# A change to a kernel

A Trainium2 kernel in raw Bass for eight cores. Each change is traced through the code before it is run; then its result is given, and at the end why.

## The inputs

The reference program's inputs, by name, type and shape, before any split over the cores:

~~~text
x: float32 [64, 64, 256]
ctx_1024: float32 [64, 64, 128]
fside_BxSx2_0: float32 [64, 64, 2]
L0_attn_Wq: float32 [256, 256]
L0_attn_bq: float32 [256]
L0_attn_Wk: float32 [256, 256]
L0_attn_bk: float32 [256]
L0_attn_Wv: float32 [256, 256]
L0_attn_bv: float32 [256]
L0_attn_Wo: float32 [256, 256]
L0_attn_bo: float32 [256]
L0_xattn_Wq: float32 [256, 256]
L0_xattn_Wkv: float32 [128, 512]
L0_xattn_Wout: float32 [256, 256]
L0_xattn_bout: float32 [256]
L0_ffn_w_gate: float32 [1024, 256]
L0_ffn_w_up: float32 [1024, 256]
L0_ffn_w_down: float32 [256, 1024]
~~~

## The kernel

This version passes the check below. Parts that the changes do not touch are left out, as marked.

~~~python
from contextlib import ExitStack
import concourse.bass as bass
from concourse import mybir
F32 = mybir.dt.float32
F32R = mybir.dt.float32r
F16 = mybir.dt.float16
BF16 = mybir.dt.bfloat16
ALU = mybir.AluOpType
ACT = mybir.ActivationFunctionType
AX_X = mybir.AxisListType.X
P = 128
NCORES = 8
SEQ = 64
NSEQ = 64 // NCORES
E = 256
CTX = 128
HID = 1024
TOK = 256
NT = NSEQ * SEQ // TOK
BPT = TOK // SEQ
NP = TOK // P
NG = 8
EC = E // P
ROWS = E // NG
VW = 64
LN_EPS = 1e-5
M_CLAMP = 60000.0
TWO_PI = (6.28125, 0.0019350051879882812, 3.0199159819149963e-07)
INV_TWO_PI = 0.15915494309189535
ROUND = 12582912.0
PI_IN = 3.1415925
HALF_PI = 1.5707963267948966
HPJ = 2
JOBS = HID // P // HPJ
ANGLES = NT * TOK * 8 // P
PACK = {"bqk": 2 * EC, "s_heads": 2, "x_heads": 4, "mask_q": SEQ, "mask_k": SEQ, "ident": P}
ROPE = {"rope_cols": 2, "pos": ANGLES}
def waits_alone(eng):
    eng.nop(nofuse=True)
class Weights:
    def __init__(self, nc, ctx, name, raw, loaded, parts=None, scale={}):
        self.nc, self.raw, self.loaded, self.scale = nc, raw, loaded, scale
        self.hi, self.lo = {}, {}
        for n, w in raw.items():
            if parts is None:
                self.hi[n], self.lo[n] = (ctx.enter_context(nc.sbuf_tensor(f"{name}_{n}_{part}", list(w.shape), F32R))[:]
# ... lines 47 to 51 left out
        self.hi_done = ctx.enter_context(nc.semaphore(f"{name}_high"))
        self.lo_done = {n: ctx.enter_context(nc.semaphore(f"{name}_{n}_low")) for n in raw}
    def __getitem__(self, n):
        return self.hi[n], self.lo[n]
    def split_high(self, act, n, p=0):
        k = self.pieces[n][p]
        act.wait_ge(self.loaded[n], 16)
        self.nc.scalar.activation(self.hi[n][:, k], self.raw[n][:, k], ACT.Copy,
                                  scale=self.scale.get(n, 1.0)).then_inc(self.hi_done, 1)
    def split_low(self, eng, unit, n, p=0):
        k = self.pieces[n][p]
        names = list(self.pieces)
        before = sum(len(self.pieces[m]) for m in names[:names.index(n)])
        eng.wait_ge(self.hi_done, before + p + 1)
        lo, raw, hi = self.lo[n][:, k], self.raw[n][:, k], self.hi[n][:, k].bitcast(F32)
        if n in self.scale:
            unit.scalar_tensor_tensor(lo, raw, self.scale[n], hi, ALU.mult, ALU.subtract).then_inc(self.lo_done[n], 1)
        else:
            unit.tensor_tensor(lo, raw, hi, ALU.subtract).then_inc(self.lo_done[n], 1)
    def wait(self, eng, *names):
        for n in names:
            eng.wait_ge(self.lo_done[n], len(self.pieces[n]))
class Norm:
    def __init__(self, sem):
        self.y = sem("residual_added")
        self.var = sem("variance_step")
        self.rstd = sem("rstd_done")
        self.new = sem("normed")
# ... lines 80 to 84 left out
        self.SPLIT = 3 * ROWS
        self.ROWS_M = self.SPLIT + const_rows
        self.ROWS_X = self.ROWS_M + 1
        self.NX = heads * SEQ // 512
        self.STEPS = NP * self.NX
# ... lines 90 to 95 left out
        self.vproj = sem("v_projected")
# ... lines 97 to 99 left out
        self.kr = [sem(f"k_rows_loaded{t}") for t in range(NT)]
        self.const_rows = sem("const_rows_loaded")
        self.spread = [sem(f"q_spread_{n}") for n in ("act", "dve")]
        self.mscore = sem("max_scores")
        self.mx = sem("maxima")
# ... lines 105 to 113 left out
        self.ahi = sem("attn_high")
# ... lines 115 to 125 left out
            self.rot = sem("rotated")
    def spreads(self, who):
        return (range(self.G - 3), range(max(0, self.G - 3), self.G))[who]
def decoder_layer(nc, a, out):
    with ExitStack() as ctx:
        build(nc, ctx, a, out)
def build(nc, ctx, a, out):
    def sb(name, shape, dt):
        return ctx.enter_context(nc.sbuf_tensor(name, shape, dt))
    def ps(name):
        return ctx.enter_context(nc.psum_tensor(name, [P, 512], F32))
    def sem(name):
        return ctx.enter_context(nc.semaphore(name))
    S = Attention(lambda n: sem(f"s_{n}"), 16, 6, False)
    C = Attention(lambda n: sem(f"x_{n}"), 32, 0, True)
    F = Norm(lambda n: sem(f"f_{n}"))
    Q3 = [sb(f"q3_{t}", [P, 4096], F32) for t in range(NT)]
    PT = [sb(f"probs{r}", [P, 2048], F32) for r in range(NP)]
    K3 = {L: sb(f"{n}_k3", [P, NT, 1024], F32) for L, n in ((S, "s"), (C, "x"))}
# ... lines 145 to 153 left out
    mx = [sb(f"maxima{t}", [P, C.MCOL], F32) for t in range(NT)]
    mT = [sb(f"maxima_t{t}", [C.MCOL, P], F16) for t in range(NT)]
    rec = sb("sums_inv", [P, NP, C.heads // 2, 2], F32)
    On = sb("attn", [P, NP, 2, P], F32)
    aT = [sb(f"attn_t_{part}", [P, NP, 2, P], F32R) for part in ("hi", "lo")]
    stats = sb("stats", [P, NT, NP, 6], F32)
    mv = sb("mean_var", [P, NT, NP, 2], F32)
    rstd = sb("rstd", [P, NT, NP], F32)
    minus_half = sb("minus_half", [P, 1], F32)
    ident_bf = sb("ident_bf", [P, P], BF16)
    mask_q, mask_k = (sb(n, [P, 512], BF16) for n in ("mask_q", "mask_k"))
    biases = sb("biases", [P, 3, E], F32)
    bv_bc, s_bo, x_bo = (biases[:, i] for i in range(3))
    angle = sb("angles", [P, 4, ANGLES], F32)
    pack = sb("small_inputs", [P, sum(PACK.values())], F32)
    rope_pack = sb("rope_inputs", [P, sum(ROPE.values())], F32)
    part = {}
    for buf, widths in ((pack, PACK), (rope_pack, ROPE)):
        at = 0
        for n, width in widths.items():
            part[n] = buf[:, at:at + width]
            at += width
# ... lines 176 to 185 left out
    def chunks(w, k):
        return w.rearrange("p (k n) -> p k n", k=k)
    def cut(buf, at, k, n):
        return buf[:, at:at + k * n].rearrange("p (k n) -> p k n", k=k)
# ... lines 190 to 196 left out
    cw = Weights(nc, ctx, "x", {"wk": cut(late[0], 512, 1, E), "wv": cut(late[0], 768, 1, E),
                                "wq": cut(late[1], 0, EC, E), "wo": cut(late[1], 512, EC, E)},
                 {"wk": s_late[0], "wv": s_late[0], "wq": s_late[1], "wo": s_late[1]})
    fw = Weights(nc, ctx, "f", {"wg": cut(Q3[0], 2048, EC, HID), "wu": cut(Q3[1], 2048, EC, HID),
                                **{f"wd{i}": cut(late[i], 0, HID // P // 2, E) for i in range(2)}}, s_fw)
    W = {S: sw, C: cw}
    psJ = [ps(f"chain{t}") for t in range(NT)]
    psX = [ps(f"scores{i}") for i in range(2)]
    psM = [ps(f"max_scores{i}") for i in range(2)]
    psO = [ps(f"pv{r}") for r in range(NP)]
    s_x = [sem(f"x_loaded{t}") for t in range(NT)]
    s_ctx = sem("ctx_loaded")
    s_tok = sem("tok_loaded")
    s_pack = sem("small_inputs_loaded")
    s_const = sem("biases_loaded")
    s_table = sem("cos_sin_stored")
    s_cs = sem("cos_sin_loaded")
    s_set = sem("minus_half_set")
    s_vset = sem("value_buffers_set")
    s_rope = sem("rope_inputs_loaded")
    s_mask = sem("masks_cast")
    s_first = sem("first_activations")
    s_chi, s_clo = sem("ctx_high"), sem("ctx_low")
    s_angle = sem("angle_step")
    s_sines = sem("cos_sin_made")
# ... lines 222 to 225 left out
    s_store = sem("out_stored")
    def q3(L, t):
        n = NG * BPT * L.G * SEQ
        return Q3[t][:].bitcast(F16)[0:L.ROWS_X, 0:n].rearrange("p (g b q) -> p g b q", g=NG, b=BPT)
    def k3(L, t):
        return K3[L][:, t].bitcast(F16)[0:L.ROWS_X, :].rearrange("p (g n) -> p g n", g=NG)
    def vb(L, t):
        return Vb[t][:, 0:NP * (L.heads * L.VS + VW)].rearrange("p (r n) -> p r n", r=NP)
    def values(L, t, b):
        return vb(L, t)[b * SEQ:(b + 1) * SEQ, :, 0:L.heads * L.VS].rearrange("p r (h w) -> p r h w", w=L.VS)[
            :, :, :, b * (L.d + 1):(b + 1) * (L.d + 1)]
    def po(L, pr):
        return psO[pr][:, 0:L.OW * L.heads // 2].rearrange("p (h w) -> p h w", w=L.OW)[:, :, 0:L.VS].rearrange(
            "p h (b e) -> p h b e", e=L.d + 1)
    def j2(bank):
        return bank[:].rearrange("p (c n) -> p c n", c=2)
    def attn_ps(t, pr):
        return psJ[t][:, bass.ts(pr, 2 * P)].rearrange("p (b r q) -> p b r q", b=2, r=2)
    def before(L, t):
        return (L, t - 1) if t else (S, NT - 1) if L is C else None
# ... lines 246 to 249 left out
    def wait_spread(eng, L, t):
        for who in range(2):
            eng.wait_ge(L.spread[who], (t + 1) * len(L.spreads(who)))
            waits_alone(eng)
    def gate_bank(n):
        return (psM, psX)[n % 2]
    def max_banks(t):
        return psM if t else psM + psX
    def last_product(L, t, pr):
        if L is F and t == NT - 1 and pr:
            return psO[pr][:, 0:E]
        return psJ[t][:, bass.ts(pr, E)]
    block = ctx.enter_context(nc.Block())
    def shift_row(eng, L, t):
        eng.wait_ge(L.mt, t + 1)
        waits_alone(eng)
        eng.dma_start(q3(L, t)[L.ROWS_M:L.ROWS_X], mT[t][0:L.MCOL]).then_inc(L.mrow[t], 16)
    @block.sync
    def _(sp):
        def move_rows(L, t, o):
            for part, done in enumerate((L.hi[o], L.lo[o])):
                sp.wait_ge(done, EC * (t + 1) if L is S else t + 1)
                waits_alone(sp)
                sp.dma_start(scratch[L][t, o, part].rearrange("r g n -> g r n"),
                             part16[o][t][:, part].rearrange("p c n -> p (c n)")).then_inc(L.scr[o][t], 16)
        def load_rows(L, t, o):
            sp.wait_ge(L.scr[o][t], 32)
            waits_alone(sp)
            both, high = (scratch[L][t, o, 0:n].rearrange("a r g n -> (a r) (g n)") for n in (2, 1))
            if o:
                to, done = k3(L, t), L.kr[t]
                sp.dma_start(to[0:ROWS].rearrange("p g n -> p (g n)"), high).then_inc(done, 16)
                sp.dma_start(to[ROWS:3 * ROWS].rearrange("p g n -> p (g n)"), both).then_inc(done, 16)
            else:
                if L is C:
                    wait_spread(sp, S, t)
                to, done = Qr[t][:].rearrange("p g n -> p (g n)"), L.qr[t]
                sp.dma_start(to[0:2 * ROWS], both).then_inc(done, 16)
                sp.dma_start(to[2 * ROWS:3 * ROWS], high).then_inc(done, 16)
        def store(t):
            for pr in range(NP):
                sp.wait_ge(F.new, NP * t + pr + 1)
                waits_alone(sp)
                sp.dma_start(x_out[t][:, pr], res[t][:, pr]).then_inc(s_store, 16)
        def load_late(i):
            sp.dma_start(late[i], a["late_w"][i]).then_inc(s_late[i], 16)
        def load_ffn(n):
            sp.dma_start(fw.raw[n], chunks(a[f"f_{n}"], EC)).then_inc(s_fw[n], 16)
        def load_ffn_down(i):
            if i:
                cw.wait(sp, "wq", "wo")
            else:
                sw.wait(sp, "wo")
                cw.wait(sp, "wk", "wv")
            waits_alone(sp)
            n = HID // P // 2
            sp.dma_start(fw.raw[f"wd{i}"], chunks(a["f_wd"], HID // P)[:, i * n:(i + 1) * n]).then_inc(s_fw[f"wd{i}"], 16)
        def load_x(t):
            sp.dma_start(x_raw[t], chunks(a["x_T"][t], EC)).then_inc(s_x[t], 16)
        load_x(0)
        sp.dma_start(s_raw["wq"], chunks(a["s_wq"], EC)).then_inc(s_w["wq"], 16)
        sp.dma_start(pack[:], a["small"]).then_inc(s_pack, 16)
        sp.dma_start(s_raw["wk"], chunks(a["s_wk"], EC)).then_inc(s_w["wk"], 16)
        load_x(1)
        sp.dma_start(s_raw["wv"], chunks(a["s_wv"], EC)).then_inc(s_w["wv"], 16)
        sp.dma_start(biases[:], a["biases"]).then_inc(s_const, 16)
        sp.dma_start(K3[C][:, :, 0:TOK], a["ctx_T"].rearrange("p (t n) -> p t n", t=NT)).then_inc(s_ctx, 16)
        load_late(0)
        move_rows(S, 0, 0)
        move_rows(S, 0, 1)
        load_rows(S, 0, 0)
        move_rows(S, 1, 0)
        load_rows(S, 0, 1)
        move_rows(S, 1, 1)
        load_rows(S, 1, 0)
        load_rows(S, 1, 1)
        sp.dma_start(stream[:].rearrange("p t r e -> p (t r) e"), chunks(a["x_tok"], NT * NP))\
            .then_inc(s_tok, 16)
        sp.wait_ge(S.mt, 1)
        waits_alone(sp)
        load_late(1)
        load_ffn("wg")
        load_ffn("wu")
        move_rows(C, 0, 1)
        shift_row(sp, S, 1)
        load_rows(C, 0, 1)
        move_rows(C, 1, 1)
        load_rows(C, 1, 1)
        for i in range(2):
            load_ffn_down(i)
        for t in range(NT):
            move_rows(C, t, 0)
            load_rows(C, t, 0)
        shift_row(sp, C, 1)
# ... lines 344 to 347 left out
    def _(pool):
        def store_angles():
            pool.wait_ge(s_sines, 2)
            waits_alone(pool)
            for k in range(2):
                pool.dma_start(table[:, k].rearrange("r (b n) -> b r n", n=ANGLES),
                             angle[:, 2 + k]).then_inc(s_table, 16)
        def load_angles():
            pool.wait_ge(s_table, 32)
            waits_alone(pool)
            pool.dma_start(cs[:].rearrange("p k n -> p (k n)"), table.rearrange("(o c) k n -> o c (k n)", o=1)
                         .to_broadcast([P // 8, 8, 2 * NT * TOK])).then_inc(s_cs, 16)
        def zero_values(L, t):
            if L is C:
                pool.wait_ge(S.pv, NP * (t + 1))
            nc.gpsimd.memset(vb(L, t), 0.0).then_inc(s_vset, 1)
            n = (NT * (L is C) + t) * 3
            pool.wait_ge(s_vset, n + 1)
            for b in range(2):
                nc.gpsimd.memset(values(L, t, b)[:, :, :, L.d:L.d + 1], 1.0).then_inc(s_vset, 1)
                pool.wait_ge(s_vset, n + 2 + b)
        def ctx_input(t):
            pool.wait_ge(s_ctx, 16)
            nc.gpsimd.tensor_copy(cx[t][0][:], ctx_raw[t]).then_inc(s_chi, 1)
            pool.wait_ge(s_chi, t + 1)
            nc.gpsimd.tensor_tensor(cx[t][1][:], ctx_raw[t], cx[t][0][:].bitcast(F32), ALU.subtract).then_inc(s_clo, 1)
        def by_cos(u):
            pool.wait_ge(C.plain, u + 1)
            if u == 0:
                pool.wait_ge(s_cs, 16)
            if u:
                pool.wait_ge(C.rot, u)
            nc.gpsimd.tensor_tensor(rot[:, 2].rearrange("p (c n) -> p c n", c=EC),
                                    rot[:, 0].rearrange("p (c n) -> p c n", c=EC),
                                    cs[:, 0:1, bass.ts(u % NT, TOK)].to_broadcast([P, EC, TOK]),
                                    ALU.mult).then_inc(C.cos, 1)
        def out_bias(L, t):
            if L is S:
                pool.wait_ge(s_tok, 16)
            else:
                pool.wait_ge(C.xtr, t + 1)
            bias = (s_bo if L is S else x_bo).rearrange("p (o n) -> p o n", o=1)
            nc.gpsimd.tensor_tensor(res[t], res[t], bias.to_broadcast([P, NP, E]), ALU.add).then_inc(L.xb, 1)
        def inverse_deviation(L, t, pr):
            pool.wait_ge(L.var, 3 * (NP * t + pr + 1))
            waits_alone(pool)
            nc.gpsimd.tensor_tensor(rstd[:, t, pr:pr + 1], rstd[:, t, pr:pr + 1], minus_half[:],
                                    ALU.pow).then_inc(L.rstd, 1)
        def hidden_low(t, j):
            n = JOBS * t + j
            pool.wait_ge(f_hhi, n + 1)
            nc.gpsimd.tensor_tensor(h_parts[j][1], hid[n % 2].rearrange("p (h n) -> p h n", h=HPJ),
                                    h_parts[j][0].bitcast(F32), ALU.subtract).then_inc(f_hlo, 1)
        nc.gpsimd.memset(minus_half[:], -0.5).then_inc(s_set, 1)
        pool.wait_ge(s_set, 1)
        for t in range(NT):
            zero_values(S, t)
        pool.dma_start(K3[S][S.SPLIT:S.ROWS_X].bitcast(F16), a["s_k_rows"].to_broadcast([7, NT, NG * TOK]))\
            .then_inc(S.const_rows, 16)
        pool.dma_start(q3(S, 0)[S.SPLIT:S.ROWS_M], a["q_rows"]).then_inc(S.const_rows, 16)
        store_angles()
        load_angles()
        for t in range(NT):
            ctx_input(t)
        cw.split_low(pool, nc.gpsimd, "wk")
        pool.wait_ge(S.vproj, NT)
        waits_alone(pool)
        pool.dma_start(q3(S, 1)[S.SPLIT:S.ROWS_M], a["q_rows"]).then_inc(S.const_rows, 16)
        pool.wait_ge(s_clo, NT)
        waits_alone(pool)
        pool.dma_start(K3[C][C.SPLIT:C.ROWS_X].bitcast(F16), a["x_k_rows"].to_broadcast([1, NT, NG * TOK]))\
            .then_inc(C.const_rows, 16)
        by_cos(0)
        cw.split_low(pool, nc.gpsimd, "wv")
        sw.split_low(pool, nc.gpsimd, "wo")
        by_cos(1)
        pool.wait_ge(s_const, 16)
        out_bias(S, 0)
        out_bias(S, 1)
        fw.split_low(pool, nc.gpsimd, "wg", 0)
        fw.split_low(pool, nc.gpsimd, "wg", 1)
        zero_values(C, 0)
        inverse_deviation(S, 0, 0)
        inverse_deviation(S, 0, 1)
        zero_values(C, 1)
        inverse_deviation(S, 1, 0)
        by_cos(2)
        inverse_deviation(S, 1, 1)
        by_cos(3)
        fw.split_low(pool, nc.gpsimd, "wd0")
        fw.split_low(pool, nc.gpsimd, "wd1")
        out_bias(C, 0)
        out_bias(C, 1)
        inverse_deviation(C, 0, 0)
# ... lines 442 to 456 left out
    def _(act):
        def high(t, o):
            act.wait_ge(S.qkproj[o], t + 1)
            bank = (psJ, psM)[o][t]
            for ch in range(EC):
                nc.scalar.activation(part16[o][t][:, 0, ch], bank[:, bass.ts(ch, TOK)], ACT.Identity,
                                     bias=bqk[:, o, ch:ch + 1]).then_inc(S.hi[o], 1)
        def plain(u):
            o, t = 1 - u // NT, u % NT
            act.wait_ge(C.qkproj[o], t + 1)
            if u:
                act.wait_ge(C.swap, u)
                act.wait_ge(C.cos, u)
            bank = (psJ, psO)[o][t]
            nc.scalar.activation(rot[:, 0], bank[:], ACT.Copy, scale=1.0 if o else C.d ** -0.5).then_inc(C.plain, 1)
        def rot_high(u):
            o, t = 1 - u // NT, u % NT
            act.wait_ge(C.rot, u + 1)
            act.wait_ge(S.scr[o][t], 32)
            nc.scalar.activation(part16[o][t][:, 0].rearrange("p c n -> p (c n)"), rot[:, 1],
                                 ACT.Copy).then_inc(C.hi[o], 1)
        def spread_q(L, t):
            act.wait_ge(L.qr[t], 32)
            if L is C:
                act.wait_ge(S.xscore, S.STEPS * (t + 1))
                fw.wait(act, ("wg", "wu")[t])
            for h in L.spreads(0):
                nc.scalar.activation(q3(L, t)[0:L.SPLIT, :, :, bass.ts(h, SEQ)].rearrange("r g b q -> r (g b) q"),
                                     Qr[t][:].rearrange("r g (b q) -> r (g b) q", q=SEQ), ACT.Copy,
                                     scale=head_rows[L][:, h:h + 1]).then_inc(L.spread[0], 1)
        def probs(L, t, k):
            pr, x = divmod(k, L.NX)
            act.wait_ge(L.xscore, t * L.STEPS + k + 1)
            prev = before(L, t)
            if prev:
                act.wait_ge(prev[0].pv, NP * prev[1] + pr + 1)
            if L is C and t == 0 and x == L.NX // 2:
                fw.wait(act, f"wd{pr}")
            nc.scalar.activation(PT[pr][:, bass.ts(x, 512)], psX[k % 2][:], ACT.Exp).then_inc(L.exp, 1)
        def attn_high(L, t, pr):
            act.wait_ge(L.atr, NP * t + pr + 1)
            prev = before(L, t)
            if prev:
                act.wait_ge(prev[0].proj, NP * prev[1] + pr + 1)
            nc.scalar.activation(aT[0][:, pr].rearrange("p r (b q) -> p b r q", b=2), attn_ps(t, pr),
                                 ACT.Copy).then_inc(L.ahi, 1)
        def input_high(tr, done, t):
            act.wait_ge(tr, t + 1)
            nc.scalar.activation(xs[t][0][:], j2(psJ[t]), ACT.Copy).then_inc(done, 1)
        def place_v(t):
            act.wait_ge(C.vproj, t + 1)
            act.wait_ge(s_vset, 3 * (NT + t + 1))
            for b in range(2):
                rows = slice(b * SEQ, (b + 1) * SEQ)
                nc.scalar.activation(values(C, t, b)[:, :, :, 0:C.d],
                                     psM[t][rows, :].rearrange("p (r h e) -> p r h e", r=NP, e=C.d),
                                     ACT.Copy).then_inc(C.vb, 1)
        def gate_tanh(t, j):
            n = JOBS * t + j
            act.wait_ge(f_gate, n + 1)
            if n == 0:
                act.wait_ge(S.xscore, NT * S.STEPS)
            if n > 1:
                act.wait_ge(f_act, n - 1)
            nc.scalar.activation(th[n % 2], gate_bank(n)[0][:], ACT.Tanh, scale=0.5).then_inc(f_tanh, 1)
        def hidden_high(t, j):
            n = JOBS * t + j
            act.wait_ge(f_hid, n + 1)
            if t:
                act.wait_ge(f_down, NP * (n - JOBS + 1))
            elif j == 0:
                act.wait_ge(S.proj, NP * NT)
            nc.scalar.activation(h_parts[j][0], hid[n % 2].rearrange("p (h n) -> p h n", h=HPJ),
                                 ACT.Copy).then_inc(f_hhi, 1)
# ... lines 531 to 533 left out
        act.wait_ge(s_angle, 9)
        nc.scalar.activation(angle[:, 3], angle[:, 0], ACT.Sin, scale=rope_cols[:, 1:2]).then_inc(s_sines, 1)
        nc.scalar.activation(angle[:, 2], angle[:, 2], ACT.Sin).then_inc(s_sines, 1)
        nc.scalar.activation(first_act[:, 1:2], minus_half[:], ACT.Exp).then_inc(s_first, 1)
        act.wait_ge(s_pack, 16)
        high(0, 0)
        high(0, 1)
        high(1, 0)
        high(1, 1)
        cw.split_high(act, "wk")
        cw.split_high(act, "wv")
        sw.split_high(act, "wo")
        plain(0)
        shift_row(act, S, 0)
        plain(1)
        probs(S, 0, 0)
        probs(S, 0, 1)
        rot_high(0)
        probs(S, 0, 2)
        probs(S, 0, 3)
        fw.split_high(act, "wg", 0)
        attn_high(S, 0, 0)
        fw.split_high(act, "wg", 1)
        rot_high(1)
        probs(S, 1, 0)
        probs(S, 1, 1)
        attn_high(S, 0, 1)
        for n in ("wq", "wo"):
            cw.split_high(act, n)
        probs(S, 1, 2)
        probs(S, 1, 3)
        attn_high(S, 1, 0)
        fw.split_high(act, "wu", 0)
        input_high(C.xtr, C.xhi, 0)
        attn_high(S, 1, 1)
        fw.split_high(act, "wu", 1)
        plain(2)
        place_v(0)
        rot_high(2)
        input_high(C.xtr, C.xhi, 1)
        plain(3)
        place_v(1)
# ... lines 576 to 602 left out
    def _(dve):
        def low(t, o):
            dve.wait_ge(S.hi[o], EC * (t + 1))
            bank = (psJ, psM)[o][t]
            for ch in range(EC):
                nc.vector.scalar_tensor_tensor(part16[o][t][:, 1, ch], bank[:, bass.ts(ch, TOK)],
                                               bqk[:, o, ch:ch + 1], part16[o][t][:, 0, ch],
                                               ALU.add, ALU.subtract).then_inc(S.lo[o], 1)
        def swapped(u):
            dve.wait_ge(C.plain, u + 1)
            if u:
                dve.wait_ge(C.lo[1 - (u - 1) // NT], (u - 1) % NT + 1)
            waits_alone(dve)
            nc.vector.stream_shuffle(rot[:, 1], rot[:, 0], [n ^ 1 for n in range(32)]).then_inc(C.swap, 1)
        def by_sin(u):
            dve.wait_ge(C.swap, u + 1)
            if u == 0:
                dve.wait_ge(s_cs, 16)
            nc.vector.tensor_tensor(rot[:, 1].rearrange("p (c n) -> p c n", c=EC),
                                    rot[:, 1].rearrange("p (c n) -> p c n", c=EC),
                                    cs[:, 1:2, bass.ts(u % NT, TOK)].to_broadcast([P, EC, TOK]),
                                    ALU.mult).then_inc(C.sin, 1)
        def rotated(u):
            dve.wait_ge(C.sin, u + 1)
            dve.wait_ge(C.cos, u + 1)
            nc.vector.tensor_tensor(rot[:, 1], rot[:, 1], rot[:, 2], ALU.add).then_inc(C.rot, 1)
        def rot_low(u):
            o, t = 1 - u // NT, u % NT
            dve.wait_ge(C.hi[o], t + 1)
            nc.vector.tensor_tensor(part16[o][t][:, 1].rearrange("p c n -> p (c n)"), rot[:, 1],
                                    part16[o][t][:, 0].rearrange("p c n -> p (c n)"),
                                    ALU.subtract).then_inc(C.lo[o], 1)
        def place_v(t):
            dve.wait_ge(S.vproj, t + 1)
            if t == 0:
                dve.wait_ge(s_vset, 3 * NT)
            for b in range(2):
                rows = slice(b * SEQ, (b + 1) * SEQ)
                bias = bv_bc[rows].rearrange("p (r h e) -> p r h e", r=1, e=S.d)
                nc.vector.tensor_tensor(values(S, t, b)[:, :, :, 0:S.d],
                                        psX[t][rows, :].rearrange("p (r h e) -> p r h e", r=NP, e=S.d),
                                        bias.to_broadcast([SEQ, NP, S.heads, S.d]), ALU.add).then_inc(S.vb, 1)
        def spread_q(L, t):
            dve.wait_ge(L.qr[t], 32)
            if L is C:
                dve.wait_ge(S.xscore, S.STEPS * (t + 1))
                fw.wait(dve, ("wg", "wu")[t])
            for h in L.spreads(1):
                nc.vector.tensor_scalar(q3(L, t)[0:L.SPLIT, :, :, bass.ts(h, SEQ)].rearrange("r g b q -> r (g b) q"),
                                        Qr[t][:].rearrange("r g (b q) -> r (g b) q", q=SEQ),
                                        head_rows[L][:, h:h + 1], None, ALU.mult).then_inc(L.spread[1], 1)
        def maxima(L, t, m):
            dve.wait_ge(L.mscore, t * L.STEPS + m + 1)
            if m == 0 and L is C:
                dve.wait_ge(S.mtr, t + 1)
            nc.vector.tensor_reduce(mx[t][:, bass.ts(m, 8)], max_banks(t)[m % len(max_banks(t))][:].rearrange("p (c k) -> p c k", k=SEQ),
                                    AX_X, ALU.max).then_inc(L.mx, 1)
        def shifts(L, t):
            dve.wait_ge(L.mtr, t + 1)
            if L is C:
                dve.wait_ge(S.mrow[t], 16)
            nc.vector.tensor_scalar(mT[t][0:L.MCOL], psJ[t][0:L.MCOL, 0:P], M_CLAMP, -M_CLAMP,
                                    ALU.min, ALU.max).then_inc(L.mt, 1)
        def normalise(L, t, pr):
            n = NP * t + pr + 1
            dve.wait_ge(L.pv, n)
            o = po(L, pr)
            inv = rec[:, pr, 0:L.heads // 2]
            nc.vector.reciprocal(inv, o[:, :, :, L.d:L.d + 1].rearrange("p h b e -> p h (b e)")).then_inc(L.rec, 1)
            dve.wait_ge(L.rec, n)
            prev = before(L, t)
            if prev:
                dve.wait_ge(prev[0].atr, NP * prev[1] + pr + 1)
            nc.vector.tensor_tensor(
                On[:, pr].rearrange("p b (h e) -> p b h e", e=L.d),
                o[:, :, :, 0:L.d].rearrange("p h b e -> p b h e"),
                inv.rearrange("p h (b e) -> p b h e", e=1).to_broadcast([P, 2, L.heads // 2, L.d]),
                ALU.mult).then_inc(L.on, 1)
        def attn_low(L, t, pr):
            dve.wait_ge(L.ahi, NP * t + pr + 1)
            nc.vector.tensor_tensor(aT[1][:, pr].rearrange("p r (b q) -> p b r q", b=2), attn_ps(t, pr),
                                    aT[0][:, pr].bitcast(F32).rearrange("p r (b q) -> p b r q", b=2),
                                    ALU.subtract).then_inc(L.alo, 1)
        def add_residual(L, t, pr):
            if L is F:
                dve.wait_ge(f_down, NP * JOBS * (t + 1) - (NP - 1 - pr if t == NT - 1 else 0))
            else:
                dve.wait_ge(L.proj, NP * t + pr + 1)
                dve.wait_ge(L.xb, t + 1)
            nc.vector.tensor_tensor(res[t][:, pr], last_product(L, t, pr), res[t][:, pr], ALU.add).then_inc(L.y, 1)
        def pair_sums(L, t, pr):
            dve.wait_ge(L.y, NP * t + pr + 1)
            nc.vector.bn_stats(stats[:, t, pr], res[t][:, pr]).then_inc(L.var, 1)
        def variance(L, t, pr):
            dve.wait_ge(L.var, 3 * (NP * t + pr) + 1)
            waits_alone(dve)
            nc.vector.bn_aggr(mv[:, t, pr], stats[:, t, pr]).then_inc(L.var, 1)
        def plus_eps(L, t, pr):
            dve.wait_ge(L.var, 3 * (NP * t + pr) + 2)
            waits_alone(dve)
            nc.vector.tensor_scalar(rstd[:, t, pr:pr + 1], mv[:, t, pr, 1:2], LN_EPS, None, ALU.add).then_inc(L.var, 1)
        def statistics(L, t, pr):
            pair_sums(L, t, pr)
            variance(L, t, pr)
            plus_eps(L, t, pr)
        def residual(L, t, pr):
            add_residual(L, t, pr)
            statistics(L, t, pr)
        def normed(L, t, pr):
            dve.wait_ge(L.rstd, NP * t + pr + 1)
            waits_alone(dve)
            nc.vector.tensor_scalar(res[t][:, pr], res[t][:, pr], mv[:, t, pr, 0:1], rstd[:, t, pr:pr + 1],
                                    ALU.subtract, ALU.mult).then_inc(L.new, 1)
        def input_low(hi_done, done, t):
            dve.wait_ge(hi_done, t + 1)
            nc.vector.tensor_tensor(xs[t][1][:], j2(psJ[t]), xs[t][0][:].bitcast(F32), ALU.subtract).then_inc(done, 1)
        def gated(t, j):
            n = JOBS * t + j
            dve.wait_ge(f_tanh, n + 1)
            if n > 1:
                dve.wait_ge(f_hlo, n - 1)
            nc.vector.scalar_tensor_tensor(hid[n % 2], th[n % 2], 1.0, gate_bank(n)[0][:],
                                           ALU.add, ALU.mult).then_inc(f_act, 1)
        def hidden(t, j):
            n = JOBS * t + j
            dve.wait_ge(f_up, n + 1)
            dve.wait_ge(f_act, n + 1)
            nc.vector.scalar_tensor_tensor(hid[n % 2], hid[n % 2], 0.5, gate_bank(n)[1][:],
                                           ALU.mult, ALU.mult).then_inc(f_hid, 1)
        def last_hidden_low():
            dve.wait_ge(f_hhi, NT * JOBS)
            nc.vector.tensor_tensor(h_parts[JOBS - 1][1], hid[(NT * JOBS - 1) % 2].rearrange("p (h n) -> p h n", h=HPJ),
                                    h_parts[JOBS - 1][0].bitcast(F32), ALU.subtract).then_inc(f_hlo_last, 1)
# ... lines 736 to 753 left out
        low(0, 0)
        low(0, 1)
        for mask, raw in ((mask_q, "mask_q"), (mask_k, "mask_k")):
            nc.vector.tensor_copy(mask[:].rearrange("p (h n) -> p h n", n=SEQ),
                                  part[raw].rearrange("p (h n) -> p h n", h=1).to_broadcast([P, 512 // SEQ, SEQ]))\
                .then_inc(s_mask, 1)
        nc.vector.tensor_copy(ident_bf[:], ident).then_inc(s_mask, 1)
        low(1, 0)
        low(1, 1)
        dve.wait_ge(s_const, 16)
        place_v(0)
        spread_q(S, 0)
        place_v(1)
        for m in range(S.STEPS):
            maxima(S, 0, m)
        shifts(S, 0)
        spread_q(S, 1)
        swapped(0)
        by_sin(0)
        maxima(S, 1, 0)
        maxima(S, 1, 1)
        rotated(0)
        maxima(S, 1, 2)
        maxima(S, 1, 3)
        shifts(S, 1)
        rot_low(0)
        swapped(1)
        normalise(S, 0, 0)
        by_sin(1)
        attn_low(S, 0, 0)
        rotated(1)
        normalise(S, 0, 1)
        rot_low(1)
        residual(S, 0, 0)
        attn_low(S, 0, 1)
        normed(S, 0, 0)
        for n in ("wq", "wo"):
            cw.split_low(dve, nc.vector, n)
        normalise(S, 1, 0)
        residual(S, 0, 1)
        attn_low(S, 1, 0)
        normed(S, 0, 1)
        normalise(S, 1, 1)
        residual(S, 1, 0)
        input_low(C.xhi, C.xlo, 0)
        attn_low(S, 1, 1)
        normed(S, 1, 0)
        add_residual(S, 1, 1)
        swapped(2)
        pair_sums(S, 1, 1)
        by_sin(2)
# ... lines 805 to 883 left out
    def _(pe):
        def mm3(out, w_hi, w_lo, x_hi, x_lo, first, last, shared=False):
            nc.tensor.matmul(out, w_hi, x_hi, start=first, stop=False, skip_group_check=shared)
            nc.tensor.matmul(out, w_hi, x_lo, start=False, stop=False, skip_group_check=shared)
            return nc.tensor.matmul(out, w_lo, x_hi, start=False, stop=last, skip_group_check=shared)
        def project_raw(t, o):
            w = s_raw["wk" if o else "wq"]
            for ch in range(EC):
                for k in range(EC):
                    last = nc.tensor.matmul((psJ, psM)[o][t][:, bass.ts(ch, TOK)], w[:, k, bass.ts(ch, P)],
                                            x_raw[t][:, k], start=k == 0, stop=k == EC - 1)
            last.then_inc(S.qkproj[o], 1)
        def project_v_raw(t):
            for pr in range(NP):
                for k in range(EC):
                    last = nc.tensor.matmul(psX[t][:, bass.ts(pr, E)], x_raw[t][:, k, bass.ts(pr, P)],
                                            s_raw["wv"][:, k], start=k == 0, stop=k == EC - 1)
            last.then_inc(S.vproj, 1)
        def project(L, t, o):
            w = W[L]["wk" if o else "wq"]
            x_hi, x_lo = cx[t] if L is C and o else xs[t]
            n_k = w[0].shape[1]
            bank = (psJ, psO if L is C else psM)[o][t]
            for ch in range(EC):
                for k in range(n_k):
                    last = mm3(bank[:, bass.ts(ch, TOK)], w[0][:, k, bass.ts(ch, P)], w[1][:, k, bass.ts(ch, P)],
                               x_hi[:, k], x_lo[:, k], k == 0, k == n_k - 1)
            last.then_inc(L.qkproj[o], 1)
        def project_v(L, t):
            if L is C:
                pe.wait_ge(S.mx, S.STEPS * NT)
            w = W[L]["wv"]
            x_hi, x_lo = cx[t] if L is C else xs[t]
            n_k = w[0].shape[1]
            bank = (psM if L is C else psX)[t]
            for pr in range(NP):
                for k in range(n_k):
                    x = bass.ts(pr, P)
                    last = mm3(bank[:, bass.ts(pr, E)], x_hi[:, k, x], x_lo[:, k, x], w[0][:, k], w[1][:, k],
                               k == 0, k == n_k - 1)
            last.then_inc(L.vproj, 1)
        def max_scores(L, t, m):
            banks = max_banks(t)
            if m >= len(banks):
                pe.wait_ge(L.mx, t * L.STEPS + m - len(banks) + 1)
            elif t:
                pe.wait_ge(L.mx, L.STEPS)
            elif L is S and m < 2:
                pe.wait_ge(S.lo[1], EC * (m + 1))
            elif L is S:
                pe.wait_ge(S.vb, 2 * (m - 1))
            elif m < 2:
                pe.wait_ge(C.vb, 2 * (m + 1))
            else:
                pe.wait_ge(S.exp, S.STEPS * NT)
            if m == 0:
                wait_spread(pe, L, t)
                pe.wait_ge(L.kr[t], 32)
                if t == 0:
                    pe.wait_ge(L.const_rows, 48 if L is S else 16)
            q, k, bank = q3(L, t), k3(L, t), banks[m % len(banks)]
            if L is S:
                nc.tensor.matmul(bank[:], ident_bf[:], mask_q[:], start=True, stop=True, skip_group_check=True)
            for i in range(8):
                g, b, h = (m * 8 + i) // (BPT * L.G // 2), (m * 8 + i) // (L.G // 2) % BPT, i % (L.G // 2)
                last = nc.tensor.matmul(bank[:, bass.ts(i, SEQ)], q[0:L.ROWS_M, g, b, bass.ts(h, P)],
                                        k[0:L.ROWS_M, g, i_chunk[b]], start=L is C and i == 0, stop=True,
                                        skip_group_check=True)
            last.then_inc(L.mscore, 1)
        def transpose_maxima(L, t):
            pe.wait_ge(L.mx, L.STEPS * (t + 1))
            waits_alone(pe)
            nc.tensor.transpose(psJ[t][0:L.MCOL, 0:P], mx[t][:, 0:L.MCOL], ident).then_inc(L.mtr, 1)
        def scores(L, t, k):
            pr, x = divmod(k, L.NX)
            if k > 1:
                pe.wait_ge(L.exp, t * L.STEPS + k - 1)
            elif t:
                pe.wait_ge(L.exp, L.STEPS)
            else:
                pe.wait_ge(L.mx, L.STEPS)
            if k == 0:
                pe.wait_ge(L.mrow[t], 16)
            q, keys, bank = q3(L, t), k3(L, t), psX[k % 2]
            if L is S:
                nc.tensor.matmul(bank[:], ident_bf[:], mask_k[:], start=True, stop=True, skip_group_check=True)
            n_g = 8 // L.G
            for b in range(2):
                for n in range(n_g):
                    g, b4 = x * n_g + n, 2 * pr + b
                    last = nc.tensor.matmul(bank[b * SEQ:(b + 1) * SEQ, bass.ts(n, L.G * SEQ)],
                                            keys[:, g, i_chunk[b4]], q[:, g, b4], start=L is C and n == 0, stop=True,
                                            skip_group_check=True)
            last.then_inc(L.xscore, 1)
        def attend(L, t, k):
            pr, x = divmod(k, L.NX)
            if x == 0:
                pe.wait_ge(L.vb, 2 * (t + 1))
                prev = before(L, t)
                if not prev:
                    pe.wait_ge(C.plain, pr + 1)
                else:
                    pe.wait_ge(prev[0].on, NP * prev[1] + pr + 1)
            pe.wait_ge(L.exp, t * L.STEPS + k + 1)
            for h in range(8 * x, 8 * x + 8):
                col = h // 2 * L.OW
                last = nc.tensor.matmul(psO[pr][(h % 2) * SEQ:(h % 2 + 1) * SEQ, col:col + VW],
                                        PT[pr][:, bass.ts(h, SEQ)], vb(L, t)[:, pr, h * L.VS:h * L.VS + VW],
                                        start=True, stop=True, skip_group_check=True)
            if x == L.NX - 1:
                last.then_inc(L.pv, 1)
        def transpose_attn(L, t, pr):
            pe.wait_ge(L.on, NP * t + pr + 1)
            if pr:
                pe.wait_ge(L.y, NP * t + pr)
            for b in range(2):
                last = nc.tensor.transpose(psJ[t][:, bass.ts(2 * pr + b, P)], On[:, pr, b], ident)
            last.then_inc(L.atr, 1)
        def project_out(L, t, pr):
            pe.wait_ge(L.alo, NP * t + pr + 1)
            wo = W[L]["wo"]
            for r in range(2):
                last = mm3(psJ[t][:, bass.ts(pr, E)], aT[0][:, pr, r], aT[1][:, pr, r], wo[0][:, r], wo[1][:, r],
                           r == 0, r == 1)
            last.then_inc(L.proj, 1)
        def transpose_input(L, done, t):
            pe.wait_ge(L.new, NP * (t + 1))
            for r in range(NP):
                for ch in range(EC):
                    last = nc.tensor.transpose(psJ[t][:, ch * TOK + r * P:ch * TOK + (r + 1) * P],
                                               res[t][:, r, bass.ts(ch, P)], ident)
            last.then_inc(done, 1)
        def gate_up(t, j):
# ... lines 1017 to 1019 left out
            if n == 0:
                pe.wait_ge(C.mx, C.STEPS * NT)
            banks = gate_bank(n)
            for which, (w, done) in enumerate(((fw["wg"], f_gate), (fw["wu"], f_up))):
                if n > 1:
                    pe.wait_ge((f_act, f_hid)[which], n - 1)
                elif n:
                    pe.wait_ge(C.exp, C.STEPS * NT)
                for h in range(HPJ):
                    for k in range(EC):
# ... lines 1030 to 1052 left out
        project_raw(0, 0)
        pe.wait_ge(s_w["wk"], 16)
        project_raw(0, 1)
        pe.wait_ge(s_x[1], 16)
        project_raw(1, 0)
        project_raw(1, 1)
        pe.wait_ge(s_w["wv"], 16)
        project_v_raw(0)
        project_v_raw(1)
        cw.wait(pe, "wk")
        for t in range(NT):
            pe.wait_ge(s_clo, t + 1)
            project(C, t, 1)
        pe.wait_ge(s_mask, 3)
        for m in range(S.STEPS):
            max_scores(S, 0, m)
        transpose_maxima(S, 0)
        max_scores(S, 1, 0)
        max_scores(S, 1, 1)
        scores(S, 0, 0)
        scores(S, 0, 1)
        attend(S, 0, 0)
        max_scores(S, 1, 2)
        scores(S, 0, 2)
        max_scores(S, 1, 3)
        attend(S, 0, 1)
        scores(S, 0, 3)
        transpose_maxima(S, 1)
        sw.wait(pe, "wo")
        attend(S, 0, 2)
        transpose_attn(S, 0, 0)
        attend(S, 0, 3)
        scores(S, 1, 0)
        project_out(S, 0, 0)
        scores(S, 1, 1)
        attend(S, 1, 0)
        transpose_attn(S, 0, 1)
        attend(S, 1, 1)
        project_out(S, 0, 1)
        scores(S, 1, 2)
        scores(S, 1, 3)
        cw.wait(pe, "wv")
        project_v(C, 0)
        transpose_attn(S, 1, 0)
# ... lines 1097 to 1101 left out
        transpose_attn(S, 1, 1)
        cw.wait(pe, "wq", "wo")
        pe.wait_ge(C.xlo, 1)
        project(C, 0, 0)
# ... lines 1106 to 1137 left out
        project_out(C, 1, 0)
        fw.wait(pe, *fw.raw)
        for j in range(JOBS):
            gate_up(0, j)
# ... lines 1142 to 1156 left out
def layout(inputs, core):
    import numpy as np
    g = {k: np.asarray(v) for k, v in inputs.items()}
    copy = np.ascontiguousarray
    def rows(b):
        return copy(np.broadcast_to(b, (P, b.shape[0])))
    def out_weights(w, d):
        return copy(w.reshape(E // d // 2, 2, d, E).transpose(1, 0, 2, 3).reshape(E, E))
    def split16(v):
        hi = v.astype(np.float16)
        return hi, (v - hi.astype(np.float64)).astype(np.float16)
    def grouped(w):
        lead = w.shape[:-1]
        return copy(np.moveaxis(w.reshape(*lead, NG // EC, EC, ROWS), -2, -3).reshape(*lead, E))
    def head_rows(d):
        rows_of = np.arange(P) % ROWS // d
        return copy((rows_of[:, None] == np.arange(ROWS // d)).astype(np.float32))
    def by_partition(w):
        return copy(w.reshape(-1, P, w.shape[1]).transpose(1, 0, 2).reshape(P, -1))
    mine = slice(core * NSEQ, (core + 1) * NSEQ)
    x = g["x"][mine].reshape(-1, E)
    pos = g["fside_BxSx2_0"][mine].reshape(-1, 2)
    a = {
        "x_tok": by_partition(x), "x_T": copy(np.stack([by_partition(x[t * TOK:(t + 1) * TOK].T) for t in range(NT)])),
        "ctx_T": copy(g["ctx_1024"][mine].reshape(-1, CTX).T),
        "s_wq": by_partition(grouped(g["L0_attn_Wq"].T)), "s_wk": by_partition(grouped(g["L0_attn_Wk"].T)),
        "s_wv": by_partition(g["L0_attn_Wv"].T),
        "biases": copy(np.stack([rows(g[n]) for n in ("L0_attn_bv", "L0_attn_bo", "L0_xattn_bout")], 1)),
        "f_wg": by_partition(g["L0_ffn_w_gate"].T), "f_wu": by_partition(g["L0_ffn_w_up"].T),
        "f_wd": by_partition(g["L0_ffn_w_down"].T),
    }
    wkv = g["L0_xattn_Wkv"]
    late = [[out_weights(copy(g["L0_attn_Wo"].T), 16), grouped(wkv[:, :E]), wkv[:, E:]],
            [grouped(g["L0_xattn_Wq"]), out_weights(g["L0_xattn_Wout"], 8)]]
    a["late_w"] = copy(np.stack([np.concatenate([w.reshape(-1, P, E).transpose(1, 0, 2).reshape(P, -1) for w in ws], 1)
                                 for ws in late]))
    freqs = (np.float32(10000.0) ** (-np.arange(2, dtype=np.float32) / np.float32(2))).astype(np.float32)
# ... lines 1194 to 1212 left out
    q_rows = np.zeros((6, NG, BPT, 2, SEQ), np.float16)
    q_rows[0:2, :, :, 0] = 1
    q_rows[2:4, :, :, 1] = 1
    q_rows[4] = -hi[:, :, :SEQ][:, None]
    q_rows[5] = -lo[:, :, :SEQ][:, None]
# ... lines 1218 to 1220 left out
def kernel(**inputs):
# ... lines 1222 to 1225 left out
    args = {n: nc.dram_tensor(f"in_{n}", v.shape, mybir.dt.from_np(v.dtype), kind="ExternalInput").ap()
            for n, v in per_core[0].items()}
    for n in "sx":
        args[f"{n}_scratch"] = nc.dram_tensor(f"{n}_split_parts", [NT, 2, 2, ROWS, NG // EC, EC * TOK], F16,
                                              kind="Internal").ap()
    args["table"] = nc.dram_tensor("cos_sin_table", [8, 2, NT * TOK], F32, kind="Internal").ap()
    out = nc.dram_tensor("out", [NSEQ * SEQ, E], F32, kind="ExternalOutput").ap()
# ... lines 1233 to 1237 left out
~~~

## The check

Each version is built for the chip and then run in the instruction-level simulator with its race detector on. The run must end, and the outputs must be finite and agree with the reference within bounds. A version can fail by a data race, a semaphore race, a deadlock, NaN or inf, wrong values, a read of memory that it has not written, or a refusal by the build. The simulator fills memory that was never written with NaN and refuses most reads of bytes that still belong to an earlier tile. The race detector takes semaphore waits and drains, with what follows from them, as order. Queue order serves between TensorE's matmuls and transposes, except in the row-tile case below; on another engine it does not order a compute instruction's write after an earlier compute instruction's read, whatever the distance. It also counts as data races, when nothing orders them, two engines on one PSUM bank and 32-partition quadrant, reads included; two matmuls from different row tiles of one tiling mode into one bank and quadrant; and two Pool instructions in which different Q7 cores both read or both write the same 16 partitions, the cores being counted from each operand's start partition. A wait on an engine's compute instruction covers its earlier compute instructions. Most reads of SBUF or PSUM bytes last written under another tensor's name are refused, padding included.

## Change 1, to the kernel above

~~~diff
--- before.py
+++ after.py
@@ -162,8 +162,10 @@
     minus_half = sb("minus_half", [P, 1], F32)
     ident_bf = sb("ident_bf", [P, P], BF16)
     mask_q, mask_k = (sb(n, [P, 512], BF16) for n in ("mask_q", "mask_k"))
-    biases = sb("biases", [P, 3, E], F32)
-    bv_bc, s_bo, x_bo = (biases[:, i] for i in range(3))
+    value_bias = sb("value_bias", [P, E], F32)
+    bv_bc = value_bias[:]
+    biases = sb("biases", [P, 2, E], F32)
+    s_bo, x_bo = (biases[:, i] for i in range(2))
     angle = sb("angles", [P, 4, ANGLES], F32)
     pack = sb("small_inputs", [P, sum(PACK.values())], F32)
     rope_pack = sb("rope_inputs", [P, sum(ROPE.values())], F32)
@@ -209,6 +211,7 @@
     s_tok = sem("tok_loaded")
     s_pack = sem("small_inputs_loaded")
     s_const = sem("biases_loaded")
+    s_bv = sem("value_bias_loaded")
     s_table = sem("cos_sin_stored")
     s_cs = sem("cos_sin_loaded")
     s_set = sem("minus_half_set")
@@ -312,9 +315,7 @@
         sp.dma_start(s_raw["wk"], chunks(a["s_wk"], EC)).then_inc(s_w["wk"], 16)
         load_x(1)
         sp.dma_start(s_raw["wv"], chunks(a["s_wv"], EC)).then_inc(s_w["wv"], 16)
-        sp.dma_start(biases[:], a["biases"]).then_inc(s_const, 16)
-        sp.dma_start(K3[C][:, :, 0:TOK], a["ctx_T"].rearrange("p (t n) -> p t n", t=NT)).then_inc(s_ctx, 16)
-        load_late(0)
+        sp.dma_start(value_bias[:], a["value_bias"]).then_inc(s_bv, 16)
         move_rows(S, 0, 0)
         move_rows(S, 0, 1)
         load_rows(S, 0, 0)
@@ -323,6 +324,11 @@
         move_rows(S, 1, 1)
         load_rows(S, 1, 0)
         load_rows(S, 1, 1)
+        sp.wait_ge(S.kr[0], 32)
+        waits_alone(sp)
+        sp.dma_start(K3[C][:, :, 0:TOK], a["ctx_T"].rearrange("p (t n) -> p t n", t=NT)).then_inc(s_ctx, 16)
+        load_late(0)
+        sp.dma_start(biases[:], a["biases"]).then_inc(s_const, 16)
         sp.dma_start(stream[:].rearrange("p t r e -> p (t r) e"), chunks(a["x_tok"], NT * NP))\
             .then_inc(s_tok, 16)
         sp.wait_ge(S.mt, 1)
@@ -330,8 +336,8 @@
         load_late(1)
         load_ffn("wg")
         load_ffn("wu")
+        shift_row(sp, S, 1)
         move_rows(C, 0, 1)
-        shift_row(sp, S, 1)
         load_rows(C, 0, 1)
         move_rows(C, 1, 1)
         load_rows(C, 1, 1)
@@ -406,6 +412,7 @@
             .then_inc(S.const_rows, 16)
         pool.dma_start(q3(S, 0)[S.SPLIT:S.ROWS_M], a["q_rows"]).then_inc(S.const_rows, 16)
         store_angles()
+        pool.wait_ge(S.kr[0], 32)
         load_angles()
         for t in range(NT):
             ctx_input(t)
@@ -417,18 +424,18 @@
         waits_alone(pool)
         pool.dma_start(K3[C][C.SPLIT:C.ROWS_X].bitcast(F16), a["x_k_rows"].to_broadcast([1, NT, NG * TOK]))\
             .then_inc(C.const_rows, 16)
-        by_cos(0)
         cw.split_low(pool, nc.gpsimd, "wv")
         sw.split_low(pool, nc.gpsimd, "wo")
-        by_cos(1)
         pool.wait_ge(s_const, 16)
         out_bias(S, 0)
         out_bias(S, 1)
+        by_cos(0)
         fw.split_low(pool, nc.gpsimd, "wg", 0)
         fw.split_low(pool, nc.gpsimd, "wg", 1)
         zero_values(C, 0)
         inverse_deviation(S, 0, 0)
         inverse_deviation(S, 0, 1)
+        by_cos(1)
         zero_values(C, 1)
         inverse_deviation(S, 1, 0)
         by_cos(2)
@@ -467,7 +474,7 @@
             if u:
                 act.wait_ge(C.swap, u)
                 act.wait_ge(C.cos, u)
-            bank = (psJ, psO)[o][t]
+            bank = (psJ, psM)[o][t]
             nc.scalar.activation(rot[:, 0], bank[:], ACT.Copy, scale=1.0 if o else C.d ** -0.5).then_inc(C.plain, 1)
         def rot_high(u):
             o, t = 1 - u // NT, u % NT
@@ -540,28 +547,28 @@
         high(0, 1)
         high(1, 0)
         high(1, 1)
+        shift_row(act, S, 0)
         cw.split_high(act, "wk")
         cw.split_high(act, "wv")
         sw.split_high(act, "wo")
-        plain(0)
-        shift_row(act, S, 0)
-        plain(1)
         probs(S, 0, 0)
         probs(S, 0, 1)
-        rot_high(0)
         probs(S, 0, 2)
         probs(S, 0, 3)
+        attn_high(S, 0, 0)
+        plain(0)
         fw.split_high(act, "wg", 0)
-        attn_high(S, 0, 0)
         fw.split_high(act, "wg", 1)
-        rot_high(1)
         probs(S, 1, 0)
+        rot_high(0)
         probs(S, 1, 1)
+        plain(1)
         attn_high(S, 0, 1)
         for n in ("wq", "wo"):
             cw.split_high(act, n)
         probs(S, 1, 2)
         probs(S, 1, 3)
+        rot_high(1)
         attn_high(S, 1, 0)
         fw.split_high(act, "wu", 0)
         input_high(C.xtr, C.xhi, 0)
@@ -760,7 +767,7 @@
         nc.vector.tensor_copy(ident_bf[:], ident).then_inc(s_mask, 1)
         low(1, 0)
         low(1, 1)
-        dve.wait_ge(s_const, 16)
+        dve.wait_ge(s_bv, 16)
         place_v(0)
         spread_q(S, 0)
         place_v(1)
@@ -768,30 +775,30 @@
             maxima(S, 0, m)
         shifts(S, 0)
         spread_q(S, 1)
-        swapped(0)
-        by_sin(0)
         maxima(S, 1, 0)
         maxima(S, 1, 1)
-        rotated(0)
         maxima(S, 1, 2)
         maxima(S, 1, 3)
         shifts(S, 1)
-        rot_low(0)
-        swapped(1)
         normalise(S, 0, 0)
-        by_sin(1)
         attn_low(S, 0, 0)
-        rotated(1)
+        swapped(0)
         normalise(S, 0, 1)
-        rot_low(1)
+        by_sin(0)
         residual(S, 0, 0)
         attn_low(S, 0, 1)
         normed(S, 0, 0)
+        rotated(0)
+        rot_low(0)
         for n in ("wq", "wo"):
             cw.split_low(dve, nc.vector, n)
+        swapped(1)
         normalise(S, 1, 0)
         residual(S, 0, 1)
+        by_sin(1)
         attn_low(S, 1, 0)
+        rotated(1)
+        rot_low(1)
         normed(S, 0, 1)
         normalise(S, 1, 1)
         residual(S, 1, 0)
@@ -903,15 +910,16 @@
             w = W[L]["wk" if o else "wq"]
             x_hi, x_lo = cx[t] if L is C and o else xs[t]
             n_k = w[0].shape[1]
-            bank = (psJ, psO if L is C else psM)[o][t]
+            if o:
+                pe.wait_ge(S.mx, S.STEPS * NT)
+            bank = (psJ, psM)[o][t]
             for ch in range(EC):
                 for k in range(n_k):
                     last = mm3(bank[:, bass.ts(ch, TOK)], w[0][:, k, bass.ts(ch, P)], w[1][:, k, bass.ts(ch, P)],
                                x_hi[:, k], x_lo[:, k], k == 0, k == n_k - 1)
             last.then_inc(L.qkproj[o], 1)
         def project_v(L, t):
-            if L is C:
-                pe.wait_ge(S.mx, S.STEPS * NT)
+            pe.wait_ge(C.plain, t + 1)
             w = W[L]["wv"]
             x_hi, x_lo = cx[t] if L is C else xs[t]
             n_k = w[0].shape[1]
@@ -980,9 +988,7 @@
             if x == 0:
                 pe.wait_ge(L.vb, 2 * (t + 1))
                 prev = before(L, t)
-                if not prev:
-                    pe.wait_ge(C.plain, pr + 1)
-                else:
+                if prev:
                     pe.wait_ge(prev[0].on, NP * prev[1] + pr + 1)
             pe.wait_ge(L.exp, t * L.STEPS + k + 1)
             for h in range(8 * x, 8 * x + 8):
@@ -1059,10 +1065,6 @@
         pe.wait_ge(s_w["wv"], 16)
         project_v_raw(0)
         project_v_raw(1)
-        cw.wait(pe, "wk")
-        for t in range(NT):
-            pe.wait_ge(s_clo, t + 1)
-            project(C, t, 1)
         pe.wait_ge(s_mask, 3)
         for m in range(S.STEPS):
             max_scores(S, 0, m)
@@ -1082,6 +1084,10 @@
         attend(S, 0, 2)
         transpose_attn(S, 0, 0)
         attend(S, 0, 3)
+        cw.wait(pe, "wk")
+        for t in range(NT):
+            pe.wait_ge(s_clo, t + 1)
+            project(C, t, 1)
         scores(S, 1, 0)
         project_out(S, 0, 0)
         scores(S, 1, 1)
@@ -1181,7 +1187,8 @@
         "ctx_T": copy(g["ctx_1024"][mine].reshape(-1, CTX).T),
         "s_wq": by_partition(grouped(g["L0_attn_Wq"].T)), "s_wk": by_partition(grouped(g["L0_attn_Wk"].T)),
         "s_wv": by_partition(g["L0_attn_Wv"].T),
-        "biases": copy(np.stack([rows(g[n]) for n in ("L0_attn_bv", "L0_attn_bo", "L0_xattn_bout")], 1)),
+        "biases": copy(np.stack([rows(g[n]) for n in ("L0_attn_bo", "L0_xattn_bout")], 1)),
+        "value_bias": rows(g["L0_attn_bv"]),
         "f_wg": by_partition(g["L0_ffn_w_gate"].T), "f_wu": by_partition(g["L0_ffn_w_up"].T),
         "f_wd": by_partition(g["L0_ffn_w_down"].T),
     }
~~~

### Trace

1. Hunks in order.
 - `biases` shrinks to `[P, 2, E]`. A new `value_bias` `[P, E]` F32 backs `bv_bc`, so SBUF bytes are unchanged.
 - New semaphore `s_bv`.
 - SP: loads `value_bias` in the old place of the bias load. The `ctx_T`, `load_late(0)` and `biases` loads move behind `S.kr[0] >= 32`. `shift_row(sp, S, 1)` goes ahead of `move_rows(C, 0, 1)`.
 - Pool: waits on `S.kr[0]` before `load_angles()`. `by_cos(0)` moves after the two `out_bias` calls, and `by_cos(1)` after `inverse_deviation(S, 0, 1)`.
 - ACT: `plain` reads `psM[t]` for o=1. `shift_row`, `plain(0)`, `plain(1)`, `rot_high(0)`, `rot_high(1)` and `attn_high(S, 0, 0)` move.
 - DVE: waits on `s_bv`. `swapped`, `by_sin`, `rotated` and `rot_low` for u=0,1 move later.
 - PE: `project` with o=1 writes `psM` behind `S.mx >= 8`. `project_v` waits on `C.plain`. `attend` loses its `C.plain` wait. The two `project(C, t, 1)` move after `attend(S, 0, 3)`.
 - `layout`: splits the host array.

2. Is each bias present before it is read? `place_v(0)` on DVE reads `bv_bc` after `dve.wait_ge(s_bv, 16)`, and the only increment of `s_bv` is the `value_bias` load. The host array is `rows(...)`, shape [128, 256], matching the tile. `out_bias(S, 0)` reads `s_bo` after Pool's `s_const` wait. The stack of two in `layout` gives [128, 2, 256], matching `biases`. This closes.

3. Can SP and Pool stick on `S.kr[0]`? `load_rows(S, 0, 1)` adds 16 twice. It needs `S.scr[1][0]` at 32, which needs `S.hi[1]` and `S.lo[1]` at 2, given by `high(0, 1)` and `low(0, 1)`. Those need `project_raw(0, 1)`, which needs neither Pool nor the late loads. Pool has already issued its constant-row DMAs by then. This closes.

4. Is `psM` free for `project(C, t, 1)`? Constants: S has 16 heads, so NX = 16·64/512 = 2 and STEPS = 4. PE waits `S.mx >= 8`, which is the last reduction, `maxima(S, 1, 3)`. Its product `max_scores(S, 1, 3)` is issued earlier on PE, and DVE reaches the reduction without any rotation step. The bank is then read by `plain(t)` under `C.qkproj[1] >= t+1`. `project_v(C, t)` rewrites it after `C.plain >= t+1`. The banks are ordered.

5. Does `attend(S, 0, 0)` still need the removed wait? It guarded `psO` against `plain` reading the old projection. That projection no longer writes `psO`, and `plain(0)` and `plain(1)` read `psM`. For u=2,3 the bank is `psJ`, as before. Removal is harmless.

6. Does `shift_row(act, S, 0)` hold ACT too early? It waits `S.mt >= 1`, from `shifts(S, 0)`, which needs `S.mtr >= 1`, hence four reductions. Those need `spread_q(S, 0)` and the key rows. ACT's part of that spread is `L.spreads(0)`; its call for t=0 is not among the printed ACT lines around this move. The passing code also had this `shift_row` before `probs(S, 0, 0)`, but that alone does not settle the new order. What changed is that the `cw`/`sw` high splits now stand behind it. For S, `G - 3` is `range(self.G - 3)`. G is in a partly left-out `__init__`, though `8 // L.G` and ROWS = 32 over head width 16 give G = 2, so `range(-1)` is empty and DVE spreads both. The wait `(t + 1) * 0` on ACT's semaphore is trivially met. The PE chain up to `transpose_maxima(S, 0)` no longer waits for `cw` "wk", since that wait moved behind `attend(S, 0, 3)`. This closes.

7. Can ACT get through `plain(0)`? It waits `C.qkproj[1] >= 1`. PE reaches `project(C, 0, 1)` after `attend(S, 0, 3)`, which needs `S.exp >= 4`, issued earlier on ACT. `cw.wait(pe, "wk")` needs ACT's split, also earlier, and Pool's `split_low`, which follows `ctx_input`; that needs `s_ctx`, loaded after `kr[0]`. `transpose_attn(S, 0, 0)` needs `S.on >= 1`, from `normalise(S, 0, 0)`, reached on DVE. This passes.

8. Can ACT get through `rot_high(0)`? ACT's new order is: `probs(S, 1, 0)`, `rot_high(0)`, `probs(S, 1, 1)`, `plain(1)`, `attn_high(S, 0, 1)`. `rot_high(0)` executes `act.wait_ge(C.rot, u + 1)`, value 1. The increment `.then_inc(C.rot, 1)` is in `rotated(0)` on DVE.
 DVE's new order is: `normalise(S, 0, 0)`, `attn_low(S, 0, 0)`, `swapped(0)`, `normalise(S, 0, 1)`, `by_sin(0)`, `residual(S, 0, 0)`, `attn_low(S, 0, 1)`, `normed(S, 0, 0)`, `rotated(0)`.
 So `attn_low(S, 0, 1)` stands in front of `rotated(0)`. It executes `dve.wait_ge(L.ahi, NP * t + pr + 1)`, which is 2·0 + 1 + 1 = 2.

9. Who takes `S.ahi` to 2? Only `attn_high` increments it: `attn_high(S, 0, 0)` gives 1, and `attn_high(S, 0, 1)` gives 2. The second is behind `rot_high(0)` in ACT's stream. Thus ACT holds at `C.rot >= 1` and DVE at `S.ahi >= 2`, each needing an instruction queued behind the other's wait. The Trainium skill's overview states that each engine has its own instruction stream and program counter and that engines synchronise only through semaphores, so neither later instruction can be reached. Nothing in the DVE list before `attn_low(S, 0, 1)` calls `rotated`; the diff removes the old `rotated(0)` between the `maxima(S, 1, ...)` calls.

10. Does DVE really arrive there? `residual(S, 0, 0)` needs `S.proj >= 1` and `S.xb >= 1`. PE gives the first through `project_out(S, 0, 0)` after `scores(S, 1, 0)`, whose needs are `S.exp >= 4` and `S.mrow[1]`; SP's `shift_row(sp, S, 1)` now precedes the wait on the C rotation, so the latter comes. Pool gives the second before `by_cos(0)`. `by_sin(0)` needs `s_cs`, whose loads precede this. Even if DVE stopped sooner, `rotated(0)` would not run and the cycle would stand.

11. Remaining places, briefly. PE continues to `attend(S, 1, 0)` and `transpose_attn(S, 0, 1)`, then stops at `attend(S, 1, 1)`, lacking `S.exp` 6. Pool passes `by_cos(0)` and stops at `inverse_deviation(S, 0, 1)`, needing `S.var` 6. The same shape recurs later: `rot_high(1)` precedes `attn_high(S, 1, 0)` on ACT, while `attn_low(S, 1, 0)` precedes `rotated(1)` on DVE. Pool's `by_cos` moves keep `C.cos` in order behind `C.plain`. No unordered access shows before the stop: `rot[:, 0]` is next rewritten by `plain(1)`, behind `C.swap` and `C.cos`.

12. Weighing: the bank moves and bias split hold, but the ACT/DVE cycle between `rot_high(0)` and `attn_low(S, 0, 1)` does not depend on timing and is met on every schedule. The forecast is a deadlock, with no earlier fault seen on the printed lines.

Verdict before the run: it deadlocks (chance of passing: 2 in 100).

### Result

The version deadlocked.

~~~text
DeadlockException: Deadlock detected!
simulate(): machine quiescent with 5 timeline(s) still parked — deadlock:
  Core 0: ACT waits for DVE, DVE waits for PE, PE waits for PL, PL waits for ACT.
  Core 0: ACT is stuck at I-341 (EventSemaphore, just before kernel.py:269): s_maxima_copied (Sem126) is 0 and must be >= 1. DVE I-610 (TensorScalarPtr, kernel.py:671) would add 1, but comes 9 instructions after I-601, where DVE is stuck; 1 more instruction would add to it.
  Core 0: DVE is stuck at I-601 (EventSemaphore, just before kernel.py:665): s_max_scores (Sem123) is 0 and must be >= 1. PE I-1049 (Matmult, kernel.py:957) would add 1, but comes 9 instructions after I-1040, where PE is stuck; 7 more instructions would add to it.
  Core 0: PE is stuck at I-1040 (EventSemaphore, just before kernel.py:954): s_const_rows_loaded (Sem120) is 32 and must be >= 48. PL I-218 (DMACopy, kernel.py:422) would add 16, but comes 4 instructions after I-214, where PL is stuck.
  Core 0: PL is stuck at I-214 (EventSemaphore, just before kernel.py:70): x_high (Sem201) is 0 and must be >= 1. ACT I-345 (Activation, kernel.py:59) would add 1, but comes 4 instructions after I-341, where ACT is stuck; 3 more instructions would add to it.
  Core 0: SP is stuck at I-99 (EventSemaphore, just before kernel.py:298): s_maxima_copied (Sem126) is 0 and must be >= 1. DVE I-610 (TensorScalarPtr, kernel.py:671) would add 1, but comes 9 instructions after I-601, where DVE is stuck; 1 more instruction would add to it.
~~~

## Trying a fix

ACT waits in `shift_row(act, S, 0)` for `s_maxima_copied` 1, from DVE's `shifts(S, 0)`. DVE needs `s_max_scores` 1 from PE, and PE needs `s_const_rows_loaded` 48 but has 32. Pool's third `q_rows` DMA stands behind `cw.split_low` of "wk", which needs `x_high` 1 from ACT's first `cw.split_high`. The change put that split behind `shift_row`; step 6 saw this but missed that `const_rows >= 48` needs it through Pool. SP only waits on the same DVE step. With ACT's splits behind `shift_row`, the count of 48 that PE waits for must not depend on them. Moving Pool's split below that DMA supplies this and keeps the change's ACT order. Steps 8, 9 and 11 found two further cycles, hidden here: DVE needs `rotated(0)` before `attn_low(S, 0, 1)` and `rotated(1)` before `attn_low(S, 1, 0)`.

~~~diff
--- before.py
+++ after.py
@@ -417,8 +417,8 @@
         for t in range(NT):
             ctx_input(t)
-        cw.split_low(pool, nc.gpsimd, "wk")
         pool.wait_ge(S.vproj, NT)
         waits_alone(pool)
         pool.dma_start(q3(S, 1)[S.SPLIT:S.ROWS_M], a["q_rows"]).then_inc(S.const_rows, 16)
+        cw.split_low(pool, nc.gpsimd, "wk")
         pool.wait_ge(s_clo, NT)
         waits_alone(pool)
@@ -787,7 +787,7 @@
         by_sin(0)
         residual(S, 0, 0)
+        rotated(0)
         attn_low(S, 0, 1)
         normed(S, 0, 0)
-        rotated(0)
         rot_low(0)
         for n in ("wq", "wo"):
@@ -797,6 +797,6 @@
         residual(S, 0, 1)
         by_sin(1)
+        rotated(1)
         attn_low(S, 1, 0)
-        rotated(1)
         rot_low(1)
         normed(S, 0, 1)
~~~

Pool's third constant-row DMA then needs only `S.vproj`, so the count reaches 48 before any split. `rotated(0)` and `rotated(1)` need their sine and cosine products, whose printed suppliers wait on neither following `attn_low`; `residual(S, 0, 1)` still precedes `by_cos(1)`'s need for `S.var` 6. No space or count changes. The risk lies in left-out PE lines and buffer aliases, where a later rotation or the new `psM` use may expose a race. Chance of passing: 77 in 100.

The patched version passed the check.

The pass confirms that the program ends, within bounds and without a reported race; it was not run on a chip. It cures the reported ring. Moving `rotated(0)` and `rotated(1)` ahead removes the other two cycles, though no run tested a hunk alone. Each `attn_low` behind them now also waits for a cosine product. "wait on neither following `attn_low`" holds for each one's own: `rotated(1)` still needs `attn_low(S, 0, 1)`, through `residual(S, 0, 1)`. "Pool's third `q_rows` DMA" is wrong: it is the third of the three DMAs that raise `S.const_rows`, and the second that loads `q_rows`. "needs only `S.vproj`" holds of the wait just before it; Pool's earlier waits, such as `s_sines`, `s_table`, `S.kr[0]` and `s_ctx`, still hold it too, but none of them needs the weight splits or `shift_row(act, S, 0)`.

## Why change 1 failed

The rule is that a wait ahead of the increment it needs, round a ring of in-order streams, never ends. The order comes from the code, the ring from the message, and the separate engine streams from the Trainium skill's overview. A chip would hang too.

The original kernel kept the ring open: ACT split "wk" before `shift_row(act, S, 0)`. In the patched version `project_v_raw` stands before `max_scores` on PE, so `S.vproj` frees the third DMA without that split.

The trace in hindsight. The forecast was right, but by another cycle than the reported one. Step 6 decided wrongly, and its "This closes" is false: it freed PE of "wk" directly, but `const_rows >= 48` still needed it through Pool.

- Step 3: Pool "has already issued its constant-row DMAs" is false; it had issued two of three.
- Step 7: "This passes" is false; ACT stops before `plain(0)`.
- Steps 9, 10 and 11: the stops they give were not reached; all five streams stopped earlier.
- Step 12: "met on every schedule" is false; the reported ring stops ACT first.

The `rot_high(0)`/`attn_low(S, 0, 1)` cycle and its u=1 twin follow from the printed code; no run showed them. Steps 2, 4 and 5 hold.

To carry over. When a wait moves ahead of other work on one engine, follow every later instruction it now delays through the other engines. For a counted semaphore, find the queue position of each increment up to the full count, here the third 16 of 48.
